# A change to a kernel

A Trainium2 kernel in Tile. Each change is traced through the code before it is run; then its result is given, and at the end why.

## The inputs

From the reference program:

~~~python
kernel_name = 'mk_seq_preln_d1_jaxref_r2_9c740d'
~~~

The reference program's inputs, by name, type and shape:

~~~text
L0_attn_x: float32 [8, 1024, 512]
L0_attn_W_DQ: float32 [512, 128]
L0_attn_W_UQ: float32 [128, 512]
L0_attn_W_QR: float32 [128, 256]
L0_attn_W_DKV: float32 [512, 128]
L0_attn_W_UK: float32 [128, 512]
L0_attn_W_UV: float32 [128, 512]
L0_attn_W_KR: float32 [512, 16]
L0_attn_W_O: float32 [512, 512]
L0_ffn_w_gate: float32 [1408, 512]
L0_ffn_w_up: float32 [1408, 512]
L0_ffn_w_down: float32 [512, 1408]
~~~

## The kernel

This version passes the check below.

~~~python
from collections import deque
from contextlib import ExitStack
import numpy as np
import concourse.bass as bass
import concourse.tile as tile
from concourse import mybir
from concourse.masks import make_identity
from concourse._compat import with_exitstack
F32 = mybir.dt.float32
U32 = mybir.dt.uint32
AF = mybir.ActivationFunctionType
ALU = mybir.AluOpType
AX = mybir.AxisListType
PSUM = bass.MemoryType.PSUM
P = 128
B, S, D = 8, 1024, 512
NH, DH, DR = 16, 32, 16
LAT = 128
FF = 1408
EPS = 1e-5
NQ = NH // 4
U = 512
NT = U // P
NDC = D // P
NFC = FF // P
BLK = 16
FCH = [(0, 512), (512, 512), (1024, 384)]
SM_SCALE = 1.0 / float(np.sqrt(np.float32(DH + DR)))
E_HI = float(np.exp(80.0 * SM_SCALE))
E_LO = float(np.exp(-80.0 * SM_SCALE))
EXP_MASK = 0x7F800000
MAGIC = 1.5 * 2.0**22
BELOW_ONE = 1.0 - 2.0**-24
@with_exitstack
def tile_mla_then_fp4_ffn(
    ctx: ExitStack,
    tc: tile.TileContext,
    x: bass.AP,
    w_dq: bass.AP,
    w_q: bass.AP,
    w_dkv: bass.AP,
    w_uk: bass.AP,
    w_uv: bass.AP,
    w_kr: bass.AP,
    w_o: bass.AP,
    w_gate: bass.AP,
    w_up: bass.AP,
    w_down: bass.AP,
    rope: bass.AP,
    fold: bass.AP,
    out: bass.AP,
):
    nc = tc.nc
    const = ctx.enter_context(tc.tile_pool(name="const", bufs=1))
    p1 = ctx.enter_context(tc.tile_pool(name="p1", bufs=1))
    p2 = ctx.enter_context(tc.tile_pool(name="p2", bufs=2))
    p3 = ctx.enter_context(tc.tile_pool(name="p3", bufs=3))
    p4 = ctx.enter_context(tc.tile_pool(name="p4", bufs=4))
    small = ctx.enter_context(tc.tile_pool(name="small", bufs=2))
    ps_sc = ctx.enter_context(tc.tile_pool(name="ps_sc", bufs=1, space=PSUM))
    ps_av = ctx.enter_context(tc.tile_pool(name="ps_av", bufs=1, space=PSUM))
    ps_t = ctx.enter_context(tc.tile_pool(name="ps_t", bufs=3, space=PSUM))
    dram = ctx.enter_context(
        tc.tile_pool(name="dram", bufs=2 * B * NT, space=bass.MemoryType.DRAM)
    )
    ET = mybir.EngineType
    ctx.enter_context(tc.manual_schedule(engines={ET.PE, ET.DVE, ET.Activation}))
    class Clock:
        pe = dve = act = 0.0
        shape = None
        soon, later = deque(), deque()
        def lay(self, q):
            cost, run, _, ready = q.popleft()
            self.dve = max(self.dve, ready) + cost
            run()
        def fill(self, until):
            while True:
                for q in (self.soon, self.later):
                    if q and max(self.dve, q[0][3]) + q[0][0] <= until and q[0][3] <= self.dve:
                        break
                else:
                    return
                self.lay(q)
        def need(self, key):
            for q in (self.soon, self.later):
                n = max((i + 1 for i, x in enumerate(q) if x[2] == key), default=0)
                for _ in range(n):
                    self.lay(q)
    clk = Clock()
    def mm(dst, par=1, **kw):
        shape = kw.get("tile_position", ()) and "rows" or dst.shape[0]
        clk.pe += 0.00168 * dst.shape[-1] / par + (0.1 if shape != clk.shape else 0.0)
        clk.shape = shape
        nc.tensor.matmul(dst, **kw)
    def on_dve(cost, ready, run):
        clk.fill(ready)
        clk.dve = max(clk.dve, ready) + cost
        run()
    def on_act(cost, run):
        clk.act = max(clk.act, clk.pe + 0.3) + cost
        run()
    def copy_out(dst, src):
        on_act(0.1 + 0.0009 * src.free_size(), lambda: nc.scalar.copy(dst, src))
    def slack(cost, run, key, soon=False, ready=0.0):
        (clk.soon if soon else clk.later).append((cost, run, key, ready))
    ident = const.tile([P, P], F32, name="ident")
    make_identity(nc, ident)
    ones = const.tile([P, DH], F32, name="ones")
    nc.vector.memset(ones, 1.0)
    neg_half = const.tile([P, 1], F32, name="neg_half")
    nc.vector.memset(neg_half, -0.5)
    wdq = const.tile([P, NDC, LAT], F32, name="wdq")
    wdkv = const.tile([P, NDC, LAT], F32, name="wdkv")
    wkr = const.tile([P, NDC, 32], F32, name="wkr")
    wqc = const.tile([P, NH, DH], F32, name="wqc")
    wqr = const.tile([P, NH, DH], F32, name="wqr")
    wuk = const.tile([P, NH, DH], F32, name="wuk")
    wuv = const.tile([P, NH * DH], F32, name="wuv")
    rope_sb = const.tile([P, S], F32, name="rope_sb")
    fold_sb = const.tile([P, 32], F32, name="fold_sb")
    wg_T = const.tile([P, NDC, FF], F32, name="wg_T")
    wu_T = const.tile([P, NDC, FF], F32, name="wu_T")
    wd_T = const.tile([P, NFC, D], F32, name="wd_T")
    def rows_of(u, t):
        b, hf = divmod(u, 2)
        r0 = hf * U + t * P
        return b, slice(r0, r0 + P)
    def load_x(u, t, pool, tag):
        b, rows = rows_of(u, t)
        xt = pool.tile([P, D], F32, tag=tag, name=f"{tag}_{u}_{t}")
        nc.sync.dma_start(out=xt, in_=x[b, rows, :])
        return xt
    xls = {(0, t): load_x(0, t, p2, "xl") for t in range(2)}
    nc.scalar.dma_start(out=wdkv, in_=w_dkv.rearrange("(c p) n -> p c n", p=P))
    nc.scalar.dma_start(out=wdq, in_=w_dq.rearrange("(c p) n -> p c n", p=P))
    nc.scalar.dma_start(out=wkr, in_=w_kr.rearrange("(c p) n -> p c n", p=P)[:, :, 32:64])
    for g in range(4):
        nc.scalar.dma_start(out=rope_sb[32 * g : 32 * g + 32, :], in_=rope[32:64, :])
        nc.scalar.dma_start(out=fold_sb[32 * g : 32 * g + 32, :], in_=fold[32:64, 32:64])
    by_head = lambda w: w.rearrange("p (h n) -> p h n", n=64)
    nc.scalar.dma_start(out=wqc, in_=by_head(w_q)[:, :, 0:32])
    nc.scalar.dma_start(out=wqr, in_=by_head(w_q)[:, :, 32:64])
    nc.scalar.dma_start(out=wuk, in_=by_head(w_uk)[:, :, 0:32])
    nc.scalar.dma_start(out=wuv, in_=w_uv)
    def bank(name):
        return ps_t.tile([P, 512], F32, tag="t", name=name)
    def turn(src, dst, n):
        pt = bank("pt").rearrange("p (n k) -> p n k", k=P)
        for i in range(n):
            nc.tensor.transpose(pt[:, i, :], src[:, i * P : (i + 1) * P], ident)
            clk.pe += 0.11
        on_act(0.56, lambda: nc.scalar.copy(dst, pt[:, 0:n, :]))
    def quantize(q, width, key):
        nb = width // BLK
        q3 = q.rearrange("p (b k) -> p b k", k=BLK)
        got = {}
        def amax():
            got["sc"] = sc = p1.tile([P, 88], F32, tag="sc", name="sc")[:, :nb]
            got["rs"] = rs = p1.tile([P, 88], F32, tag="rs", name="rs")[:, :nb]
            nc.vector.tensor_reduce(rs, q3, AX.X, ALU.max, apply_absolute_value=True)
        def scales():
            sc, rs = got["sc"], got["rs"]
            nc.vector.tensor_scalar(sc, rs, 1.0 / 6.0, None, ALU.mult)
            nc.vector.scalar_tensor_tensor(rs, sc, -4.0, rs, ALU.mult, ALU.add)
            nc.vector.scalar_tensor_tensor(rs, sc, -2.0, rs, ALU.mult, ALU.add)
            nc.vector.scalar_tensor_tensor(sc, rs, 1.0 / 6.0, sc, ALU.mult, ALU.add)
            nc.vector.tensor_scalar(sc, sc, 1e-12, None, ALU.max)
            nc.vector.reciprocal(rs, sc)
        slack(0.06 + 0.0011 * width, amax, key)
        slack(1.1 + 0.008 * nb, scales, key)
        for o in range(0, width, 512):
            step = min(512, width - o)
            part, bl = q[:, o : o + step], slice(o // BLK, (o + step) // BLK)
            nbl = step // BLK
            part3 = part.rearrange("p (b k) -> p b k", k=BLK)
            def times(which, part3=part3, bl=bl, nbl=nbl):
                by = got[which][:, bl].unsqueeze(2).to_broadcast([P, nbl, BLK])
                if which == "sc":
                    nc.vector.tensor_tensor(part3, part3, by, ALU.mult)
                else:
                    nc.vector.scalar_tensor_tensor(
                        part3, part3, BELOW_ONE, by, ALU.mult, ALU.mult
                    )
            def steps(part=part, step=step):
                got["m"] = m = p1.tile([P, 512], F32, tag="m", name="m")[:, :step]
                nc.vector.tensor_scalar(
                    m.bitcast(U32), part.bitcast(U32), EXP_MASK, None, ALU.bitwise_and
                )
                nc.vector.tensor_scalar(m, m, 1.0, MAGIC, ALU.max, ALU.mult)
            def to_grid(op, part=part):
                nc.vector.tensor_tensor(part, part, got["m"], op)
            pass_cost = 0.06 + 0.00125 * step
            slack(pass_cost, lambda f=times: f("rs"), key)
            slack(1.2 * pass_cost, steps, key)
            slack(pass_cost, lambda f=to_grid: f(ALU.add), key)
            slack(pass_cost, lambda f=to_grid: f(ALU.subtract), key)
            slack(pass_cost, lambda f=times: f("sc"), key)
    def weight_pieces():
        chunks = []
        for c in range(NFC):
            rows = slice(c * P, (c + 1) * P)
            chunks.append((w_gate[rows, :], wg_T[:, :, rows], D))
            chunks.append((w_up[rows, :], wu_T[:, :, rows], D))
        for c in range(NDC):
            rows = slice(c * P, (c + 1) * P)
            for off, width in FCH:
                f0 = off // P
                chunks.append(
                    (w_down[rows, off : off + width], wd_T[:, f0 : f0 + width // P, rows], width)
                )
        raws = {}
        def load(i):
            src, _, width = chunks[i]
            raws[i] = p2.tile([P, FF], F32, tag="h", name="wraw")[:, :width]
            nc.sync.dma_start(out=raws[i], in_=src)
            quantize(raws[i], width, ("w", i))
        def piece(i):
            _, dst, width = chunks[i]
            if i == 0:
                load(0)
                load(1)
            clk.need(("w", i))
            turn(raws.pop(i), dst, width // P)
            if i + 2 < len(chunks):
                load(i + 2)
        return [(0.5, lambda i=i: piece(i)) for i in range(len(chunks))]
    def normed(xt, key):
        got = {}
        def stats():
            st = small.tile([P, 6], F32, tag="st", name="st")
            got["mv"] = mv = small.tile([P, 2], F32, tag="mv", name="mv")
            ve = small.tile([P, 1], F32, tag="ve", name="ve")
            got["rstd"] = rstd = small.tile([P, 1], F32, tag="rstd", name="rstd")
            nc.vector.bn_stats(st, xt)
            nc.vector.bn_aggr(mv, st)
            nc.vector.tensor_scalar(ve, mv[:, 1:2], EPS, None, ALU.add)
            nc.gpsimd.tensor_tensor(rstd, ve, neg_half, ALU.pow)
        def scaled():
            nc.vector.tensor_scalar(
                xt, xt, got["mv"][:, 0:1], got["rstd"], ALU.subtract, ALU.mult
            )
        return [(0.9, stats, key), (0.5, scaled, key)]
    def begin_norms(jobs, soon=False):
        parts = [normed(*job) for job in jobs]
        for k in range(2):
            for part in parts:
                slack(*part[k], soon)
    proj = {}
    def project_pieces(u):
        hf = u % 2
        state = {}
        def fetch(*ts):
            for t in ts:
                if (u, t) not in xls:
                    xls[u, t] = load_x(u, t, p2, "xl")
        def norms(*ts):
            begin_norms([(xls[u, t], ("x", u, t)) for t in ts], True)
        def rows_turned(t):
            g, k = divmod(t, 2)
            if k == 0:
                state["xnT"] = p1.tile([P, NDC, 256], F32, tag="xnT", name=f"xnT_{u}_{g}")
            clk.need(("x", u, t))
            turn(xls.pop((u, t)), state["xnT"][:, :, k * P : (k + 1) * P], NDC)
        def latent(g, w, dst):
            cols = slice(g * 256, (g + 1) * 256)
            pp = bank("pp")
            for i in range(NDC):
                mm(
                    pp[:, :256],
                    lhsT=w[:, i, :],
                    rhs=state["xnT"][:, i, :],
                    start=(i == 0),
                    stop=(i == NDC - 1),
                )
            copy_out(dst[:, cols], pp[:, :256])
        def rotation(g):
            if g == 0:
                proj[u] = tuple(
                    pool.tile([P, U], F32, tag=tag, name=f"{tag}_{u}")
                    for pool, tag in ((p2, "cq"), (p2, "ckv"), (p3, "kr"))
                )
            pr = bank("pr")
            for i in range(NDC):
                mm(
                    pr[32 * i : 32 * i + 32, :256],
                    par=4,
                    lhsT=wkr[:, i, :],
                    rhs=state["xnT"][:, i, :],
                    start=True,
                    stop=True,
                )
            krp = p1.tile([P, 256], F32, tag="krp", name="krp")
            tab = rope_sb[:, hf * U + g * 256 : hf * U + (g + 1) * 256]
            on_dve(
                0.4, clk.pe + 0.3, lambda: nc.vector.tensor_tensor(krp, pr[:, :256], tab, ALU.mult)
            )
            state["krp"] = krp
            latent(g, wdkv, proj[u][1])
        def rotated(g):
            latent(g, wdq, proj[u][0])
            pf = bank("pf")
            for i in range(4):
                mm(
                    pf[32 * i : 32 * i + 32, :256],
                    par=4,
                    lhsT=fold_sb,
                    rhs=state["krp"],
                    start=True,
                    stop=True,
                )
            copy_out(proj[u][2][:, g * 256 : (g + 1) * 256], pf[:, :256])
        def both(*fs):
            for f in fs:
                f()
        return [
            (0.0, lambda: fetch(0, 1)),
            (0.01, lambda: norms(0, 1)),
            (0.5, lambda: rows_turned(0)),
            (0.5, lambda: both(lambda: rows_turned(1), lambda: fetch(2, 3))),
            (2.3, lambda: both(lambda: rotation(0), lambda: norms(2, 3))),
            (2.2, lambda: rotated(0)),
            (0.5, lambda: rows_turned(2)),
            (0.5, lambda: rows_turned(3)),
            (2.3, lambda: rotation(1)),
            (2.2, lambda: rotated(1)),
        ]
    values = {}
    def project_v(u):
        _, ckv, _ = proj[u]
        v = p2.tile([P, NT, NH * DH], F32, tag="v", name=f"v_{u}")
        for t in range(NT):
            pv = bank("pv")
            mm(pv, lhsT=ckv[:, t * P : (t + 1) * P], rhs=wuv, start=True, stop=True)
            copy_out(v[:, t, :], pv)
        values[u] = v
    keys, quads = {}, {}
    def quad_pieces(u, hq):
        b, hf = divmod(u, 2)
        heads = slice(4 * hq, 4 * hq + 4)
        quad = lambda w: w[:, heads, :].rearrange("p h n -> p (h n)")
        def content():
            cq, ckv, _ = proj[u]
            pk = bank("pk")
            mm(pk, lhsT=quad(wuk), rhs=ckv, start=True, stop=True)
            if hf == 0:
                kT = p4.tile([P, U], F32, tag="kT0", name=f"kT0_{u}_{hq}")
            else:
                kT = p2.tile([P, U], F32, tag="kT1", name=f"kT1_{u}_{hq}")
            copy_out(kT, pk)
            keys[u, hq] = kT
            pq = bank("pq")
            mm(pq, lhsT=quad(wqc), rhs=cq, start=True, stop=True)
            qc = p2.tile([P, U], F32, tag="qc", name=f"qc_{u}_{hq}")
            copy_out(qc, pq)
            quads[u, hq] = [qc]
        def rotary():
            cq, _, _ = proj[u]
            pr = bank("pqr")
            mm(pr, lhsT=quad(wqr), rhs=cq, start=True, stop=True)
            qr = p2.tile([P, U], F32, tag="qr", name=f"qr_{u}_{hq}")
            tab = rope_sb[:, hf * U : (hf + 1) * U]
            on_dve(0.7, clk.pe + 0.3, lambda: nc.vector.tensor_tensor(qr, pr, tab, ALU.mult))
            quads[u, hq].append(qr)
        return content, rotary
    pending, closing, silus = deque(), deque(), deque()
    def flush(n):
        while len(pending) > n:
            pending.popleft()()
    FIRST = 4
    live = {}
    def claim(name, key):
        if len(live) == 3:
            old = next(k for k, done in live.items() if done)
            clk.need(old)
            del live[old]
        live[key] = False
        return p3.tile([P, 4, 512], F32, tag="pT", name=name)
    def score_step(u, hq, j, qc, qr, acc, aT):
        b, hf = divmod(u, 2)
        first_q = max(0, j - 4 * hf)
        off = first_q * P
        wide = 2 * (U - off)
        uk = 2 * b + j // 4
        blk = slice((j % 4) * P, (j % 4 + 1) * P)
        sc = ps_sc.tile([P, 4, 512], F32, tag="sc", name="sc_ps")
        clk.pe = max(clk.pe, score_step.free)
        for keys_T, q_T, begin in ((keys[uk, hq], qc, True), (proj[uk][2], qr, False)):
            for i in range(4):
                rows = slice(32 * i, 32 * i + 32)
                mm(
                    sc[:, i, off:],
                    par=4,
                    lhsT=keys_T[rows, blk],
                    rhs=q_T[rows, off:],
                    start=begin,
                    stop=not begin,
                    tile_position=(32 * i, 0),
                )
        key = ("sum", u, hq, j)
        pT = claim("pT", key)
        halves = [slice(0, 2), slice(2, 4)]
        done = []
        for k, half in enumerate(halves):
            part = pT[:, half, off:]
            on_act(
                0.18 + 0.00083 * wide,
                lambda: nc.scalar.activation(
                    part, sc[:, 2 * k : 2 * k + 2, off:], AF.Exp, scale=SM_SCALE
                ),
            )
            done.append(clk.act)
        score_step.free = clk.act + 0.1
        while silus:
            silus.popleft()()
        for half, ready in zip(halves, done):
            part = pT[:, half, off:]
            on_dve(
                0.1 + 0.00062 * wide,
                ready,
                lambda: nc.vector.tensor_scalar(part, part, E_HI, E_LO, ALU.min, ALU.max),
            )
            if j >= 4 * hf:
                diag = pT[:, half, off : off + P]
                nc.gpsimd.affine_select(
                    out=diag,
                    in_=diag,
                    pattern=[[0, 2], [1, P]],
                    compare_op=ALU.is_ge,
                    fill=0.0,
                    base=0,
                    channel_multiplier=-1,
                )
        ready = clk.dve + (0.7 if j >= 4 * hf else 0.1)
        last = j == 4 * hf + 3
        summed = u >= FIRST
        if j == 0:
            acc.append(pT)
        elif summed:
            for half in halves:
                whole, part = acc[0][:, half, off:], pT[:, half, off:]
                slack(
                    0.08 + 0.00125 * wide,
                    lambda a=whole, b=part: nc.vector.tensor_tensor(a, a, b, ALU.add),
                    key,
                    True,
                    ready,
                )
        def weigh():
            v = values[uk]
            if j == 0:
                acc.append(ps_av.tile([P, U], F32, tag="num", name="num"))
                if not summed:
                    acc.append(bank("den"))
            clk.pe = max(clk.pe, ready)
            for dst in acc[1:]:
                for i in range(4):
                    h = 4 * hq + i
                    mm(
                        dst[32 * i : 32 * i + 32, off:],
                        par=4,
                        lhsT=v[:, j % 4, h * DH : (h + 1) * DH] if dst is acc[1] else ones,
                        rhs=pT[:, i, off:],
                        start=(j == 0),
                        stop=last,
                        skip_group_check=True,
                    )
            live[key] = j > 0 or not summed
            if last:
                copy_out(aT, acc[1])
                if summed:
                    closing.append(divide)
                else:
                    normalise(acc[2])
        def divide():
            clk.need(key)
            clk.pe = max(clk.pe, clk.dve)
            den = bank("den")
            for i in range(4):
                mm(
                    den[32 * i : 32 * i + 32, :],
                    par=4,
                    lhsT=ones,
                    rhs=acc[0][:, i, :],
                    start=True,
                    stop=True,
                )
            del live["sum", u, hq, 0]
            normalise(den)
        def normalise(den):
            clk.need("normal")
            rc = p1.tile([P, U], F32, tag="rc", name="rc")
            one = p1.tile([P, U // 32], F32, tag="one", name="one")
            blocks = lambda x: x.rearrange("p (b k) -> p b k", k=32)
            wide_one = one.unsqueeze(2).to_broadcast([P, U // 32, 32])
            on_dve(0.65, clk.pe + 0.3, lambda: nc.vector.transpose(rc, den))
            slack(0.2, lambda: nc.vector.reciprocal(one, blocks(rc)[:, :, 0]), "normal", True)
            slack(0.65, lambda: nc.vector.transpose(blocks(rc), wide_one), "normal", True)
            slack(0.7, lambda: nc.vector.tensor_tensor(aT, aT, rc, ALU.mult), "normal", True)
        pending.append(weigh)
    score_step.free = 0.0
    fillers, urgent = deque(), deque()
    def attention(u):
        hf = u % 2
        nj = 4 * hf + 4
        widths = [U - max(0, j - 4 * hf) * P for j in range(nj)]
        widths = [w + 192 for w in widths]
        whole, spent = NQ * sum(widths), 0
        total, gone = sum(c for c, _ in fillers), 0.0
        aTs = []
        for hq in range(NQ):
            qc, qr = quads.pop((u, hq))
            acc = []
            aT = p4.tile([P, U], F32, tag="aT", name=f"aT_{u}_{hq}")
            aTs.append(aT)
            ahead = deque(quad_pieces(u, hq + 1) if hq + 1 < NQ else ())
            for j in range(nj):
                score_step(u, hq, j, qc, qr, acc, aT)
                flush(1)
                if urgent and j == 2:
                    fetch_wo()
                if ahead and j >= nj - 3:
                    ahead.popleft()()
                spent += widths[j]
                while fillers and (gone + fillers[0][0] / 2) * whole < total * spent:
                    c, run = fillers.popleft()
                    run()
                    gone += c
                if hq == 0 and j == 0:
                    project_v(u)
                if closing and j == 1:
                    closing.popleft()()
                while urgent and j == 2:
                    urgent.popleft()()
        return aTs
    mids, outs = {}, {}
    def fetch_wo():
        outs["wo"] = claim("wo", "wo")
        nc.sync.dma_start(out=outs["wo"], in_=w_o.rearrange("(c p) n -> p c n", p=P))
    def out_proj(u, t, aTs):
        wo = outs["wo"]
        if t == 0:
            outs[u, 0] = load_x(u, 0, p3, "xo")
            clk.need("normal")
        if t + 1 < NT:
            outs[u, t + 1] = load_x(u, t + 1, p3, "xo")
        xt = outs.pop((u, t))
        po = bank("po")
        for i in range(NQ):
            mm(
                po,
                lhsT=aTs[i][:, t * P : (t + 1) * P],
                rhs=wo[:, i, :],
                start=(i == 0),
                stop=(i == NQ - 1),
            )
        on_dve(0.7, clk.pe + 0.3, lambda: nc.vector.tensor_tensor(xt, po, xt, ALU.add))
        mid = dram.tile([P, D], F32, tag="mid", name=f"mid_{u}_{t}")
        nc.sync.dma_start(out=mid, in_=xt)
        mids[u, t] = mid
        if t == NT - 1:
            del live["wo"]
    tiles = [(u, t) for u in range(2 * B) for t in range(NT)]
    ys, hs, ends = {}, {}, {}
    def fetch(n):
        ys[n] = p2.tile([P, D], F32, tag="y", name=f"y_{n}")
        nc.sync.dma_start(out=ys[n], in_=mids[tiles[n]])
    def begin(n):
        begin_norms([(ys[n], ("y", n))])
        quantize(ys[n], D, ("y", n))
    def hidden(n, w, off, width):
        pg = bank("pg")[:, :width]
        for i in range(NDC):
            mm(
                pg,
                lhsT=ys[n][:, i, :],
                rhs=w[:, i, off : off + width],
                start=(i == 0),
                stop=(i == NDC - 1),
            )
        return pg
    def turned(n):
        clk.need(("y", n))
        yT = p1.tile([P, NDC, P], F32, tag="yT", name="yT")
        turn(ys[n], yT, NDC)
        ys[n] = yT
        hs[n] = p2.tile([P, FF], F32, tag="h", name="h")
    def gate(n, k):
        off, width = FCH[k]
        copy_out(hs[n][:, off : off + width], hidden(n, wg_T, off, width))
        if k == 2:
            silus.append(
                lambda: on_act(4.0, lambda: nc.scalar.activation(hs[n], hs[n], AF.Silu))
            )
    def up(n, k):
        while silus:
            silus.popleft()()
        off, width = FCH[k]
        h = hs[n][:, off : off + width]
        pg = hidden(n, wu_T, off, width)
        on_dve(
            0.1 + 0.00115 * width,
            max(clk.pe + 0.3, clk.act),
            lambda: nc.vector.tensor_tensor(h, pg, h, ALU.mult),
        )
        if k == 2:
            ys.pop(n)
            quantize(hs[n], FF, ("h", n))
    hTs = {}
    def hidden_turned(n, k):
        if k == 0:
            clk.need(("h", n))
            hTs[n] = p1.tile([P, NFC, P], F32, tag="hT", name="hT")
            ends[n] = p3.tile([P, D], F32, tag="xo", name=f"xr_{n}")
            nc.sync.dma_start(out=ends[n], in_=mids.pop(tiles[n]))
        off, width = FCH[k]
        f0, c = off // P, width // P
        turn(hs[n][:, off : off + width], hTs[n][:, f0 : f0 + c, :], c)
    def down(n):
        hT = hTs[n]
        pd = bank("pd")
        for i in range(NFC):
            mm(pd, lhsT=hT[:, i, :], rhs=wd_T[:, i, :], start=(i == 0), stop=(i == NFC - 1))
            if i == 3:
                hidden_turned(n, 2)
                hs.pop(n)
            if i == 7 and n + 2 < len(tiles):
                turned(n + 2)
        hTs.pop(n)
        xt = ends.pop(n)
        on_dve(0.7, clk.pe + 0.3, lambda: nc.vector.tensor_tensor(xt, pd, xt, ALU.add))
        u, t = tiles[n]
        b, rows = rows_of(u, t)
        nc.sync.dma_start(out=out[b, rows, :], in_=xt)
    def ffn_pieces():
        last = len(tiles) - 1
        yield 0.0, 0, lambda: fetch(0)
        yield 0.0, 0, lambda: begin(0)
        yield 0.5, 0, lambda: turned(0)
        for n in range(last + 1):
            for k in range(3):
                yield (3.4, 3.4, 2.6)[k], n, lambda n=n, k=k: gate(n, k)
                if k < 2 and n < last:
                    yield 0.0, n + 1, lambda n=n, f=(fetch, begin)[k]: f(n + 1)
            if n > 0:
                yield 0.5, n, lambda n=n: hidden_turned(n - 1, 0)
            yield 3.4, n, lambda n=n: up(n, 0)
            if n > 0:
                yield 0.5, n, lambda n=n: hidden_turned(n - 1, 1)
            yield 3.4, n, lambda n=n: up(n, 1)
            yield 2.6, n, lambda n=n: up(n, 2)
            if n > 0:
                yield 10.3, min(n + 1, last), lambda n=n: down(n - 1)
            else:
                yield 0.5, 1, lambda: turned(1)
        for k in range(2):
            yield 0.5, last, lambda k=k: hidden_turned(last, k)
        yield 9.8, last, lambda: down(last)
    ffn = deque(ffn_pieces())
    n_units = 2 * B
    def merged(own, other):
        own, other = deque(own), deque(other)
        whole = [max(1e-9, sum(c for c, _ in x)) for x in (own, other)]
        gone = [0.0, 0.0]
        while own or other:
            k = 0 if own and (not other or gone[0] * whole[1] <= gone[1] * whole[0]) else 1
            c, run = (own, other)[k].popleft()
            gone[k] += c
            yield c, run
    weight_work = deque(weight_pieces())
    n_weights = len(weight_work)
    for _, run in project_pieces(0):
        run()
    for run in quad_pieces(0, 0):
        run()
    for u in range(n_units):
        if u > 0:
            urgent.extend(lambda t=t, aTs=aTs: out_proj(u - 1, t, aTs) for t in range(NT))
        own = []
        if u + 1 < n_units:
            own.extend(project_pieces(u + 1))
            content, rotary = quad_pieces(u + 1, 0)
            own.extend([(1.7, content), (0.9, rotary)])
        take = []
        if u < FIRST:
            upto = n_weights * (5, 18, 23, 36)[u] // 36
            while weight_work and n_weights - len(weight_work) < upto:
                take.append(weight_work.popleft())
        else:
            left = sum((13, 5)[v % 2 == 0] for v in range(u, n_units))
            within = sum(c for c, n, _ in ffn if n < len(tiles) - NT)
            budget = within * (13, 5)[u % 2 == 0] / left
            while ffn and budget > 0 and ffn[0][1] < NT * u:
                c, _, run = ffn.popleft()
                budget -= c
                take.append((c, run))
        fillers.extend(merged(own, take))
        aTs = attention(u)
        while fillers:
            fillers.popleft()[1]()
    flush(0)
    while closing:
        closing.popleft()()
    fetch_wo()
    for t in range(NT):
        out_proj(n_units - 1, t, aTs)
        for _ in range(4):
            if ffn and ffn[0][1] < len(tiles) - NT:
                ffn.popleft()[2]()
    while ffn:
        ffn.popleft()[2]()
def _rope_table():
    f = np.float32
    inv = f(10000.0) ** (-np.arange(0, DR, 2, dtype=f) / f(DR))
    ang = np.arange(S, dtype=f)[:, None] * inv.astype(f)
    cos, sin = np.cos(ang).T, np.sin(ang).T
    table = np.ones((2, 64, S), f)
    table[:, 32:48] = np.repeat(cos, 2, axis=0)
    table[:, 48:64:2] = -sin
    table[:, 49:64:2] = sin
    return np.ascontiguousarray(table.reshape(P, S))
def _fold():
    m = np.zeros((P, P), np.float32)
    for h in (32, 96):
        for i in range(DR):
            for r in (0, DR):
                for c in (0, DR):
                    m[h + r + i, h + c + i] = 1.0
    return m
def _swapped(w):
    r, n = w.shape
    return w.reshape(r, n // 2, 2)[:, :, ::-1].reshape(r, n)
def kernel(**inputs):
    import concourse.bacc as _bacc
    from concourse.bass_utils import run_bass_kernel_spmd as _run
    a = {k: np.asarray(v) for k, v in inputs.items()}
    w_qr, w_kr = a["L0_attn_W_QR"], a["L0_attn_W_KR"]
    heads = lambda w, d: w.reshape(LAT, NH, d)
    w_q = np.concatenate(
        [heads(a["L0_attn_W_UQ"], DH), heads(w_qr, DR), heads(_swapped(w_qr), DR)], axis=2
    ).reshape(LAT, NH * 64)
    uk = heads(a["L0_attn_W_UK"], DH)
    w_uk = np.concatenate([uk, np.zeros_like(uk)], axis=2).reshape(LAT, NH * 64)
    one = np.concatenate([np.zeros((D, 32), w_kr.dtype), w_kr, _swapped(w_kr)], axis=1)
    w_kr2 = np.concatenate([one, one], axis=1)
    given = [
        ("x", a["L0_attn_x"]),
        ("w_dq", a["L0_attn_W_DQ"]),
        ("w_q", w_q),
        ("w_dkv", a["L0_attn_W_DKV"]),
        ("w_uk", w_uk),
        ("w_uv", a["L0_attn_W_UV"]),
        ("w_kr", w_kr2),
        ("w_o", a["L0_attn_W_O"]),
        ("w_gate", a["L0_ffn_w_gate"]),
        ("w_up", a["L0_ffn_w_up"]),
        ("w_down", a["L0_ffn_w_down"]),
        ("rope", _rope_table()),
        ("fold", _fold()),
    ]
    nc = _bacc.Bacc("TRN2", target_bir_lowering=False, num_devices=1)
    arrays, args = {}, []
    for name, v in given:
        v = np.ascontiguousarray(v)
        arrays[f"in_{name}_dram"] = v
        args.append(
            nc.dram_tensor(
                f"in_{name}_dram", v.shape, mybir.dt.from_np(v.dtype), kind="ExternalInput"
            ).ap()
        )
    args.append(nc.dram_tensor("out_0_dram", (B, S, D), F32, kind="ExternalOutput").ap())
    with tile.TileContext(nc) as tc:
        tile_mla_then_fp4_ffn(tc, *args)
    r = _run(nc, [arrays], core_ids=[0])
    return r.results[0]["out_0_dram"]
~~~

## The check

Each version is built for the chip and then run in the instruction-level simulator with its race detector on. The run must end, and the outputs must be finite and agree with the reference within bounds. A version can fail by a data race, a semaphore race, a deadlock, NaN or inf, wrong values, a read of memory that it has not written, or a refusal by the build. The simulator fills memory that was never written with NaN and refuses most reads of bytes that still belong to an earlier tile. Tile gives a tile its slot at its first write; tiles of one tag take their slots in the order in which the code first writes them, while other ready work may be reordered; a deadlock over slots is found when the kernel is built. The race detector takes semaphore waits and drains, with what follows from them, as order. Queue order serves between TensorE's matmuls and transposes, except in the row-tile case below; on another engine it does not order a compute instruction's write after an earlier compute instruction's read, whatever the distance. It also counts as data races, when nothing orders them, two engines on one PSUM bank and 32-partition quadrant, reads included; two matmuls from different row tiles of one tiling mode into one bank and quadrant; and two Pool instructions in which different Q7 cores both read or both write the same 16 partitions, the cores being counted from each operand's start partition. A wait on an engine's compute instruction covers its earlier compute instructions. Most reads of SBUF or PSUM bytes last written under another tensor's name are refused, padding included.

## Change 1, to the kernel above

~~~diff
--- before.py
+++ after.py
@@ -227,10 +227,10 @@
     def normed(xt, key):
         got = {}
         def stats():
-            st = small.tile([P, 6], F32, tag="st", name="st")
-            got["mv"] = mv = small.tile([P, 2], F32, tag="mv", name="mv")
-            ve = small.tile([P, 1], F32, tag="ve", name="ve")
-            got["rstd"] = rstd = small.tile([P, 1], F32, tag="rstd", name="rstd")
+            pool, tag = (small, "nx") if key[0] == "x" else (p1, "ny")
+            own = pool.tile([P, 10], F32, tag=tag, name=tag)
+            st, ve = own[:, 0:6], own[:, 8:9]
+            got["mv"], got["rstd"] = mv, rstd = own[:, 6:8], own[:, 9:10]
             nc.vector.bn_stats(st, xt)
             nc.vector.bn_aggr(mv, st)
             nc.vector.tensor_scalar(ve, mv[:, 1:2], EPS, None, ALU.add)
@@ -313,8 +313,8 @@
             for f in fs:
                 f()
         return [
-            (0.0, lambda: fetch(0, 1)),
-            (0.01, lambda: norms(0, 1)),
+            (1.0, lambda: fetch(0, 1)),
+            (1.5, lambda: norms(0, 1)),
             (0.5, lambda: rows_turned(0)),
             (0.5, lambda: both(lambda: rows_turned(1), lambda: fetch(2, 3))),
             (2.3, lambda: both(lambda: rotation(0), lambda: norms(2, 3))),
~~~

### Trace

1. Hunk 1 (`normed.stats`): four `small` tiles `st`, `mv`, `ve`, `rstd` (2 slots each) become one `[P, 10]` tile. Its tag is `nx` in `small` (2 slots) for x rows or `ny` in `p1` (1 slot) for y rows; columns are 0:6, 6:8, 8:9 and 9:10. Hunk 2: the pacing costs of `fetch(0, 1)` and `norms(0, 1)` go from 0.0/0.01 to 1.0/1.5, which moves their place and their successors' among the fillers.

2. Names and operands. The chained assignment gives the same pair to `got["mv"], got["rstd"]` and then to `mv, rstd`, so both uses resolve. The keys are `("x", u, t)` and `("y", n)`, so `key[0] == "x"` separates them. `bn_stats` writes columns 0:6, `bn_aggr` reads these and writes 6:8, `ve` goes to 8, and the Pool `pow` reads 8 and writes 9. `scaled` reads 6 and 9. No column is read before its write, and no two fields overlap. All operands are fp32 in SBUF from partition 0, so the two pointer scalars share a dtype.

3. Space. Small tiles padded to 32 B took 4 tags × 2 × 32 = 256 B per partition; now a 40 B tile padded to 64 B takes 2 × 64 + 64 = 192 B. There is no growth.

4. Can `nx` with two slots block? `begin_norms` appends stats0, stats1, scaled0, scaled1 to `soon`. `norms(2, 3)` is appended only after `rows_turned(1)`, whose `clk.need(("x", u, 1))` has laid scaled1. So stats2 takes its slot after both earlier readers on DVE; the next unit's norms come after this unit's `rows_turned(3)`. At most two are live.

5. Can `ny` with one slot block? `begin(n)` passes one job, so `later` gets stats(n), scaled(n), then the quantize passes. `fill` and `need` both use `popleft`, so stats(n+1) never precedes scaled(n). The x norms, laid from `soon` in between, use another tag. Waiting for the freed slot thus means waiting for DVE work earlier in the manual order, plus the Pool `pow`, on which scaled(n) already waits. Tile orders the reuse against every accessor, the Pool read of column 8 included. The suspected cycle is absent.

6. Pool: `pow` covers 128 partitions on native cores, as does `neg_half`. The Trainium skill warns that Pool instructions do not synchronise across cores, but `pow` reads only what DVE wrote, across a semaphore. No conflict arises.

7. Hunk 2: own work sums to 16.1 instead of 13.61. Can `content` of (u+1, 0) now take a `qc` slot too early? It comes with 2.6 left: before at 11.01/13.61 = 81%, now at 13.5/16.1 = 84%. `merged` keeps both lists near the same fraction, so it starts at about 84% of `total`, while the fourth quad starts at 75% of `spent`. By then `ahead` has issued `quad_pieces(u, 3)` and quad 2's scores are all on PE. The move is to the later, safer side; leftovers are drained after `attention`.

8. Can an FFN `fetch(n)` precede its `mids` entry, which `urgent` makes at hq 0, j 2? The `take` list is unchanged, since its budget uses FFN costs only. A tile costs about 30, `within` about 1770, shares 5 and 13 of 108. At u = 4 the work starts with n = 0, long written. At u = 14 it spans roughly tiles 49 to 52, and `fetch(52)` (unit 13) falls about 70% in, against `urgent` at about 21%. At u = 15 tile 56 (unit 14) is fetched about 45% in, with `urgent` near 10%. A shift of a few percent stays inside these margins.

9. Later `fetch(0, 1)`: the `xl` slots were freed by transposes of the preceding unit, already issued. Each sync DMA depends on work issued earlier in the code. For u = 0 the tiles are preloaded and the pieces run straight through, costs unused. `xnT`, `krp` and `proj[u]` keep their own order. `rows_turned` still calls `need` before transposing, so a late norm is forced first. In the projection and quad pieces the PSUM `t` banks rotate with their reads issued at once.

10. Weighing: no fault was found. The riskiest access is the single `ny` slot's rewrite by `bn_stats`, closed by the FIFO `cost, run, _, ready = q.popleft()` with stats and scaled adjacent in `later`. The forecast is that the check will pass.

Verdict before the run: it passes the check (chance of passing: 92 in 100).

### Result

The version passed the check. It also gave the right result on a Trainium2 chip.

## Why change 1 passed

A near version deadlocked:

~~~text
DeadlockException: Deadlock detected!
Tile xo_3_3_4574 (needed by I-4575, InstDMACopy from kernel.py::131) is waiting for a slot of tag 'xo' of pool 'p3' (bufs=3); all of that tag's slots are held by xo_3_0_4545, xo_3_1_4547, xo_3_2_4563.
Tile xl_5_2_4541 (needed by I-4542, InstDMACopy from kernel.py::131) is waiting for a slot of tag 'xl' of pool 'p2' (bufs=2); all of that tag's slots are held by xl_5_0_4345, xl_5_1_4347.
Tile y_3_5021 (needed by I-5022, InstDMACopy from kernel.py::566) is waiting for a slot of tag 'y' of pool 'p2' (bufs=2); all of that tag's slots are held by y_1_4390, y_2_4690.
[cut]
~~~

From that version to this one:

~~~diff
--- before.py
+++ after.py
@@ -228,8 +228,8 @@
         got = {}
         def stats():
-            st = small.tile([P, 6], F32, tag="st", name="st")
-            got["mv"] = mv = small.tile([P, 2], F32, tag="mv", name="mv")
-            ve = small.tile([P, 1], F32, tag="ve", name="ve")
-            got["rstd"] = rstd = small.tile([P, 1], F32, tag="rstd", name="rstd")
+            pool, tag = (small, "nx") if key[0] == "x" else (p1, "ny")
+            own = pool.tile([P, 10], F32, tag=tag, name=tag)
+            st, ve = own[:, 0:6], own[:, 8:9]
+            got["mv"], got["rstd"] = mv, rstd = own[:, 6:8], own[:, 9:10]
             nc.vector.bn_stats(st, xt)
             nc.vector.bn_aggr(mv, st)
~~~

The risk is slot order between x-row and y-row norms on the manually ordered DVE queue. Each `stats` takes slots that come free only after its `scaled`. In the near version both kinds used the tags `mv` and `rstd` of `small`, two slots each. The x jobs go through `soon` as stats, stats, scaled, scaled and the y job through `later`, so the two can interleave: with one y pair and one x pair held, a third `stats` waits for a `scaled` that stands behind it in the DVE order.

The changed line `pool, tag = (small, "nx") if key[0] == "x" else (p1, "ny")` ends that sharing. FIFO `q.popleft()` then keeps each kind within its own slots: two x rows, one y row. The rule comes from the code and the check's statement that a tag's first writes follow code order.

The message shows `xl_5_0`, `xl_5_1`, `y_1` and `y_2` held, so x rows of unit 5 and FFN rows were unreleased together. It is cut and names no `small` tile, so the exact interleaving is likely only. Since only these lines differ from the near version, they hold the remedy. The kernel before the change shared the tags too; likely only its pacing (0.0 and 0.01) kept the jobs apart.

The trace in hindsight. Steps 4 and 5 decided it: separate tags, with FIFO order inside each. Step 8 miscounts. "`within` about 1770" is about 1785: 19.8 + 58 × 30.1 + 19.8. Ignoring small budget overshoot, "`fetch(52)` (unit 13) falls about 70% in" is about 49%, and "tile 56 (unit 14) is fetched about 45% in" is about 36%. Both stay beyond the `urgent` points, 1728/8192 = 21.1% and 2112/19456 = 10.9%, so its conclusion stands. Step 7's sums, 13.61 and 16.1, recount correctly. The pass settles the doubts about the moved `content`, the later fetches and the one-slot `ny` tag for this schedule. The trace did not say that the new pacing with shared tags would deadlock, which the near run shows.

To carry over. When repacing moves work between two queues that feed one manually ordered engine, check every pool tag that both queues' jobs share: count the slots held between first write and last access over all interleavings, or see that each queue has its own tag, with slots enough for its own jobs in FIFO order.
